# Order of the tensor engine's per-slot work on the shared `ps_y` bank in a fused cross-attention and routed-FFN kernel

A Trainium2 kernel in raw Bass, reviewed for correctness before it was run.

## The reference

~~~python
import numpy as np
import jax
import jax.numpy as jnp
def _softmax(x, axis=-1):
    return jax.nn.softmax(x, axis=axis)
def _gelu(x):
    return jax.nn.gelu(x, approximate=True)
def _silu(x):
    return jax.nn.silu(x)
def _sigmoid(x):
    return jax.nn.sigmoid(x)
def _layernorm(x, axis=-1, eps=1e-05):
    m = jnp.mean(x, axis=axis, keepdims=True)
    v = jnp.var(x, axis=axis, keepdims=True)
    return (x - m) / jnp.sqrt(v + eps)
def _scatter_add(tgt, idx, src, axis=0):
    return tgt.at[idx].add(src)
def _segment_sum(src, seg, n):
    return jax.ops.segment_sum(src, seg, n)
kernel_name = 'mk_xattn_ffn_d1_seqx_r4_ac5f2b'
def setup_inputs(seed: int=0):
    np.random.seed(seed)
    _w = jnp.asarray
    def _rec_inputs():
        import jax
        import jax.numpy as jnp
        _rk = jax.random.key(seed)
        x = -0.0002928 + 1 * jax.random.normal(jax.random.fold_in(_rk, 1), (128, 128, 256), jnp.float32)
        _lenS = 128 - jax.random.randint(jax.random.fold_in(_rk, 7), (128,), 0, max(1, 128 // 4) + 1, jnp.int32)
        _lenS2 = 128 - jax.random.randint(jax.random.fold_in(_rk, 8), (128,), 0, max(1, 128 // 4) + 1, jnp.int32)
        _ctx_1024P = jax.random.normal(jax.random.fold_in(_rk, 11), (128, 16, 256), jnp.float32)
        _ctx_1024c = jax.random.dirichlet(jax.random.fold_in(_rk, 511), 0.3 * jnp.ones((16,), jnp.float32), (128, 128))
        _ctx_1024t = jnp.einsum('bsk,bkd->bsd', _ctx_1024c, _ctx_1024P)
        _ctx_1024t = _ctx_1024t * jax.lax.rsqrt(jnp.mean(jnp.square(_ctx_1024t)) + 1e-12) * 0.953939
        ctx_1024 = -1.39393e-06 + 0.999914 * (_ctx_1024t + 0.3 * jax.random.normal(jax.random.fold_in(_rk, 611), (128, 128, 256), jnp.float32))
        return (x, ctx_1024)
    x, ctx_1024 = _rec_inputs()
    def _L0_xattn_setup():
        import jax, jax.numpy as jnp
        import numpy as np
        import math
        B, T, E, H = (2, 512, 256, 16)
        D = E // H
        key = jax.random.key(seed)
        ks = jax.random.split(key, 8)
        s = 1.0 / math.sqrt(E)
        return {'input': jax.random.normal(ks[0], (B, T, E), jnp.float32), 'encoded_features': jax.random.normal(ks[1], (B, T, E), jnp.float32), 'Wq': jax.random.normal(ks[2], (E, E), jnp.float32) * s, 'bq': jnp.zeros((E,), jnp.float32), 'Wkv': jax.random.normal(ks[3], (E, 2 * E), jnp.float32) * s, 'bkv': jnp.zeros((2 * E,), jnp.float32), 'Wo': jax.random.normal(ks[4], (E, E), jnp.float32) * s, 'bo': jnp.zeros((E,), jnp.float32)}
    _L0_xattn_all = _L0_xattn_setup()
    _L0_xattn_in = {k: v for k, v in _L0_xattn_all.items() if k in ('Wq', 'bq', 'Wkv', 'bkv', 'Wo', 'bo')}
    del _L0_xattn_all
    def _L0_ffn_setup():
        import jax, jax.numpy as jnp
        import numpy as np
        CAPACITY_RATIO = 0.75
        key = jax.random.key(seed)
        k1, k2, k3 = jax.random.split(key, 3)
        B, L, D = (4, 2048, 256)
        x = jax.random.normal(k1, (B, L, D), dtype=jnp.float32)
        w_router = jax.random.normal(k2, (D,), dtype=jnp.float32) * 0.02
        w_block = jax.random.normal(k3, (D, D), dtype=jnp.float32) * 0.02
        return {'x': x, 'w_router': w_router, 'w_block': w_block}
    _L0_ffn_all = _L0_ffn_setup()
    _L0_ffn_in = {k: v for k, v in _L0_ffn_all.items() if k in ('w_router', 'w_block')}
    del _L0_ffn_all
    return {'x': x, 'ctx_1024': ctx_1024, 'L0_xattn_Wq': _L0_xattn_in['Wq'], 'L0_xattn_bq': _L0_xattn_in['bq'], 'L0_xattn_Wkv': _L0_xattn_in['Wkv'], 'L0_xattn_bkv': _L0_xattn_in['bkv'], 'L0_xattn_Wo': _L0_xattn_in['Wo'], 'L0_xattn_bo': _L0_xattn_in['bo'], 'L0_ffn_w_router': _L0_ffn_in['w_router'], 'L0_ffn_w_block': _L0_ffn_in['w_block']}
def reference(x, ctx_1024, L0_xattn_Wq, L0_xattn_bq, L0_xattn_Wkv, L0_xattn_bkv, L0_xattn_Wo, L0_xattn_bo, L0_ffn_w_router, L0_ffn_w_block):
    import jax
    import jax.numpy as jnp
    def _L0_xattn_ref(input, encoded_features, Wq, bq, Wkv, bkv, Wo, bo):
        import jax, jax.numpy as jnp
        import numpy as np
        import math
        B, T, E, H = (2, 512, 256, 16)
        D = E // H
        b, tq, _ = input.shape
        tk = encoded_features.shape[1]
        q = (input @ Wq + bq).reshape(b, tq, H, D).transpose(0, 2, 1, 3)
        kv = (encoded_features @ Wkv + bkv).reshape(b, tk, 2, H, D).transpose(2, 0, 3, 1, 4)
        k, v = (kv[0], kv[1])
        scores = jnp.einsum('bhqd,bhkd->bhqk', q, k) / math.sqrt(D)
        attn = jax.nn.softmax(scores, axis=2)
        out = jnp.einsum('bhqk,bhkd->bhqd', attn, v)
        out = out.transpose(0, 2, 1, 3).reshape(b, tq, H * D)
        return out @ Wo + bo
    def _L0_ffn_ref(x, w_router, w_block):
        import jax, jax.numpy as jnp
        import numpy as np
        CAPACITY_RATIO = 0.75
        B, L, D = x.shape
        k = max(1, int(L * CAPACITY_RATIO))
        scores = jnp.einsum('bld,d->bl', x, w_router)
        _, top_idx = jax.lax.top_k(scores, k)
        selected = jnp.take_along_axis(x, top_idx[:, :, None], axis=1)
        processed = jax.nn.gelu(jnp.einsum('bkd,de->bke', selected, w_block))
        batch_idx = jnp.arange(B)[:, None]
        out = x.at[batch_idx, top_idx].set(processed)
        return out
    x = x + _L0_xattn_ref(_layernorm(x, axis=-1), ctx_1024, L0_xattn_Wq, L0_xattn_bq, L0_xattn_Wkv, L0_xattn_bkv, L0_xattn_Wo, L0_xattn_bo)
    x = x + _L0_ffn_ref(_layernorm(x, axis=-1), L0_ffn_w_router, L0_ffn_w_block)
    return x
_drawn_inputs = setup_inputs
def setup_inputs(seed=0):
    import zlib
    import numpy as np
    out = dict(_drawn_inputs(seed))
    spreads = {'L0_xattn_bq': (0.0, 0.1), 'L0_xattn_bkv': (0.0, 0.1), 'L0_xattn_bo': (0.0, 0.1)}
    factors = {}
    for name, (base, spread) in spreads.items():
        noise = np.random.default_rng([zlib.crc32(name.encode()), seed]).standard_normal(out[name].shape)
        drawn = base * np.exp(spread * noise) if base else spread * noise
        out[name] = jnp.asarray(drawn.astype(out[name].dtype))
    for name, factor in factors.items():
        out[name] = (out[name] * factor).astype(out[name].dtype)
    return out
~~~

## The kernel before

This version failed with a data race:

~~~text
PsumBankConflict: PSUM bank conflict (core 0): Activation READ(ps_y) and the earlier PE WRITE(ps_y) both use PSUM bank 5, partitions 0-31, and nothing orders them: the earlier instruction is PE instruction #663 and engine Activation is only synchronized with PE instructions through #662. Two engines may not access one 2048-byte PSUM bank within the same 32-partition quadrant at the same time, reads included and whether or not their bytes overlap (here partitions 0-7 on PE and 0-127 on Activation): the bank is one single-ported RAM per partition and the hardware does not arbitrate. On trn2 the NEFF runs to completion and NRT reports TRAINIUM_NC_ERROR_TYPE_PSUM_COLLISION (NRT_EXEC_COMPLETED_WITH_ERR, code 1004), a colliding read can return corrupted data and a colliding Activation or DVE write is mostly dropped; measured for every pairing of a PE write, an Activation read or write and a DVE read or write in one block, clean across quadrants and across banks. Order the two with a semaphore wait, or put them on different banks. (neuron-cc's scheduler fences such pairs, in a pass concourse does not run; Tile serializes the accesses to each PSUM bank.)
Prior Instruction I-1138 :  PE Matmult out=[dt.float32@ps_y_set+256:[[512, 8], [1, 128]]] in=[dt.float32@ident_set:[[128, 128], [1, 128]], dt.float32@z_sb_set+256:[[4128, 128], [258, 8]]] start_tensor_calc=True stop_tensor_calc=True is_transpose=True tile_size=(128, 32) tile_position=(0, 0)  update:S[score_mm]+=8
[cut]
~~~

~~~python
from contextlib import ExitStack
import concourse.bass as bass
from concourse import mybir
def cross_attention_routed_ffn(
    nc: bass.Bass,
    x: bass.AP,
    ctx_in: bass.AP,
    w_q: bass.AP,
    b_q: bass.AP,
    w_kv: bass.AP,
    b_kv: bass.AP,
    w_o: bass.AP,
    b_o: bass.AP,
    w_router: bass.AP,
    w_block: bass.AP,
    out: bass.AP,
):
    f32 = mybir.dt.float32
    f32r = mybir.dt.float32r
    ALU = mybir.AluOpType
    ACT = mybir.ActivationFunctionType
    AX = mybir.AxisListType
    B, T, E = x.shape
    H = 16
    D = E // H
    P = 128
    C = E // P
    J = 4
    KEEP = int(T * 0.75)
    DROP = T - KEEP
    EPS = 1e-5
    LOWEST = -3.4028234663852886e38
    SCALE = 1.0 / D ** 0.5
    assert T == P and E == C * P and B % 16 == 0 and DROP % 8 == 0
    BODY = 16
    GROUP = 8
    DVE_SUMS = 1
    ZW = E + 2
    ctx = ExitStack()
    with ctx:
        def sb(name, shape, dt=f32):
            return ctx.enter_context(nc.sbuf_tensor(name, shape, dt))
        def sem(name):
            return ctx.enter_context(nc.semaphore(name))
        x_sb = sb("x_sb", [P, 8, E])
        c_sb = sb("c_sb", [P, 8, E])
        xb_sb = sb("xb_sb", [P, 8, E])
        xhat = sb("xhat", [P, 2, E])
        t_hi = sb("t_hi", [P, 4, 2, C, 2 * T], f32r)
        t_lo = sb("t_lo", [P, 4, 2, C, 2 * T], f32r)
        q_raw = sb("q_raw", [P, C, 2, T])
        q_eo = sb("q_eo", [P, 2, C, 2, 2, T])
        k_sb = sb("k_sb", [P, 2, C, 2 * T])
        v_sb = sb("v_sb", [P, 2, E])
        v_pad = sb("v_pad", [P, 2, H // 2, 2, 2 * D])
        e_sb = sb("e_sb", [P, 2, J, C, 2, T])
        o_hi = sb("o_hi", [P, 2, E], f32r)
        o_lo = sb("o_lo", [P, 2, E], f32r)
        x1_sb = sb("x1_sb", [P, 4, E])
        y_sb = sb("y_sb", [P, 16, E])
        y_hi = sb("y_hi", [P, 2, E], f32r)
        y_lo = sb("y_lo", [P, 2, E], f32r)
        z_sb = sb("z_sb", [P, 16, ZW])
        s_sb = sb("s_sb", [P, 16, E])
        w_hi = {n: sb(f"w_{n}_hi", [P, C, ZW if n == "z" else E], f32r) for n in "qkvoz"}
        w_lo = {n: sb(f"w_{n}_lo", [P, C, ZW if n == "z" else E], f32r) for n in "qkvoz"}
        bq_sb = sb("bq_sb", [P, C])
        bk_sb = sb("bk_sb", [P, C])
        bv_sb = sb("bv_sb", [P, E])
        bo_sb = sb("bo_sb", [P, E])
        ident = sb("ident", [P, P])
        head_mask = sb("head_mask", [P, 2])
        eps_sb = sb("eps_sb", [P, 1])
        minus_half = sb("minus_half", [P, 1])
        st1 = sb("st1", [P, 2, 6])
        mv1 = sb("mv1", [P, 4, 2])
        ve1 = sb("ve1", [P, 4])
        rstd1 = sb("rstd1", [P, 4])
        st2 = sb("st2", [P, 2, 6])
        mv2 = sb("mv2", [P, 4, 2])
        ve2 = sb("ve2", [P, 4])
        rstd2 = sb("rstd2", [P, 4])
        neg_max = sb("neg_max", [P, 2, H])
        sums = sb("sums", [P, 2, H])
        recip = sb("recip", [P, 2, H])
        fence_sb = sb("fence_sb", [1, 3])
        cand = sb("cand", [GROUP, T])
        top8 = sb("top8", [GROUP, 8])
        keep_row = sb("keep_row", [GROUP, T])
        keep_col = sb("keep_col", [P, 2, GROUP])
        raw = e_sb[:, :, :, :, :, :].rearrange("p a b c d e -> p (a b c d e)")
        raw_w, at = {}, 0
        for n in "qkvoz":
            width = ZW if n == "z" else E
            raw_w[n] = raw[:, at:at + C * width].rearrange("p (c e) -> p c e", c=C)
            at += C * width
        ps_s = ctx.enter_context(nc.psum_tensor("ps_s", [P, J, C, 2, T], f32))
        ps_a = ctx.enter_context(nc.psum_tensor("ps_a", [P, 512], f32))
        ps_y = ctx.enter_context(nc.psum_tensor("ps_y", [P, 512], f32))
        ps_attn, ps_proj = ps_a[:, 0:E], ps_a[:, E:2 * E]
        ps_vy = ps_y[:, 0:E]
        ps_cand, ps_keep = ps_y[0:GROUP, E:E + T], ps_y[:, E + T:E + T + GROUP]
        ps_t = ctx.enter_context(nc.psum_tensor("ps_t", [P, 512], f32))
        ps_q = ctx.enter_context(nc.psum_tensor("ps_q", [P, 512], f32))
        x_in = [sem(f"x_in{i}") for i in range(8)]
        c_in = [sem(f"c_in{i}") for i in range(8)]
        stored = [sem(f"stored{i}") for i in range(4)]
        w_in = sem("w_in")
        const_ready = sem("const_ready")
        mask_step = sem("mask_step")
        v_pad_zero = sem("v_pad_zero")
        parity_ready = sem("parity_ready")
        head_mask_ready = sem("head_mask_ready")
        w_hi_ready = sem("w_hi_ready")
        w_lo_ready = sem("w_lo_ready")
        st1_ready, mv1_ready, ve1_ready, rstd1_ready = sem("st1_r"), sem("mv1_r"), sem("ve1_r"), sem("rstd1_r")
        st2_ready, mv2_ready, ve2_ready, rstd2_ready = sem("st2_r"), sem("mv2_r"), sem("ve2_r"), sem("rstd2_r")
        xhat_ready = sem("xhat_ready")
        xb_ready = sem("xb_ready")
        t_mm = sem("t_mm")
        t_hi_ready = sem("t_hi_ready")
        t_lo_ready = sem("t_lo_ready")
        q_mm = sem("q_mm")
        q_raw_ready = sem("q_raw_ready")
        q_eo_ready = sem("q_eo_ready")
        k_mm = sem("k_mm")
        k_ready = sem("k_ready")
        s_mm = [sem(f"s_mm{j}") for j in range(J)]
        max_ready = [sem(f"max_ready{j}") for j in range(J)]
        exp_ready = [sem(f"exp_ready{j}") for j in range(J)]
        sum_ready = sem("sum_ready")
        recip_ready = sem("recip_ready")
        v_mm = sem("v_mm")
        v_ready = sem("v_ready")
        v_pad_ready = sem("v_pad_ready")
        a_mm = sem("a_mm")
        o_hi_ready = sem("o_hi_ready")
        o_lo_ready = sem("o_lo_ready")
        o_mm = sem("o_mm")
        x1_ready = sem("x1_ready")
        y_ready = sem("y_ready")
        y_mm = sem("y_mm")
        y_hi_ready = sem("y_hi_ready")
        y_lo_ready = sem("y_lo_ready")
        z_mm = sem("z_mm")
        z_ready = sem("z_ready")
        s_ready = sem("s_ready")
        gelu_ready = sem("gelu_ready")
        d_ready = sem("d_ready")
        score_mm = sem("score_mm")
        cand_ready = sem("cand_ready")
        top_found = sem("top_found")
        top_dropped = sem("top_dropped")
        keep_row_ready = sem("keep_row_ready")
        keep_mm = sem("keep_mm")
        keep_col_ready = sem("keep_col_ready")
        final_ready = sem("final_ready")
        block = ctx.enter_context(nc.Block())
        class Slot:
            def __init__(self, eng, i, u, values):
                self.eng, self.i, self.u, self.values = eng, i, u, values
            def has(self, lag, count=1):
                if not isinstance(self.i, int):
                    return True
                b = BODY * self.i + self.u + lag
                return 0 <= b and b + count <= B
            def rows(self, dram, lag, count):
                b = self.u + lag
                view = dram.rearrange("(n b) t e -> n t b e", b=BODY)
                return view[self.i + b // BODY, :, b % BODY:b % BODY + count, :]
            def wait(self, semaphore, lag):
                k = self.u + lag + 1
                self.wait_value(semaphore, k)
            def wait_value(self, semaphore, k):
                if isinstance(self.i, int):
                    if BODY * self.i + k > 0:
                        self.eng.wait_ge(semaphore, min(BODY * self.i + k, B))
                    return
                assert BODY + k > 0
                if k not in self.values:
                    self.values[k] = self.eng.snap(self.i * BODY + k)
                self.eng.wait_ge(semaphore, self.values[k])
            def wait_dma(self, sems, lag, per):
                b = self.u + lag
                semaphore = sems[(b // per) % len(sems)]
                self.wait_value(semaphore, 16 * (b // 16) + 16)
        def run(eng, slot, first, last):
            n = B // BODY
            for u in range(first, BODY):
                slot(Slot(eng, 0, u, {}))
            with eng.Fori(1, n - 1) as i:
                values = {}
                for u in range(BODY):
                    slot(Slot(eng, i, u, values))
            for u in range(last - (n - 1) * BODY):
                slot(Slot(eng, n - 1, u, {}))
        def group_at(s, phase, lag):
            return s.u % GROUP == phase and s.has(-lag, GROUP)
        FIRST, LAST = -6, B + 10
        @block.sync
        def _(sp):
            for n, src in (("q", w_q), ("k", w_kv[:, 0:E]), ("v", w_kv[:, E:2 * E]), ("o", w_o)):
                sp.dma_start(raw_w[n], src.rearrange("(c p) e -> p c e", p=P)).then_inc(w_in, 16)
            sp.dma_start(raw_w["z"][:, :, 0:E], w_block.rearrange("(c p) e -> p c e", p=P)).then_inc(w_in, 16)
            with nc.allow_non_contiguous_dma(reason="vectors of 256 elements, once"):
                sp.dma_start(raw_w["z"][:, :, E:E + 1], w_router.rearrange("(c p a) -> p c a", p=P, a=1)).then_inc(w_in, 16)
                sp.dma_start(bq_sb[:, :], b_q.rearrange("(c p) -> p c", p=P)).then_inc(w_in, 16)
                sp.dma_start(bk_sb[:, :], b_kv[0:E].rearrange("(c p) -> p c", p=P)).then_inc(w_in, 16)
            sp.dma_start(bv_sb[:, :], b_kv[E:2 * E].rearrange("(a e) -> a e", a=1).to_broadcast([P, E])).then_inc(w_in, 16)
            sp.dma_start(bo_sb[:, :], b_o.rearrange("(a e) -> a e", a=1).to_broadcast([P, E])).then_inc(w_in, 16)
            def slot(s):
                if s.u % 2 == 0 and s.has(10):
                    s.wait(xhat_ready, 3)
                    s.wait(xb_ready, 3)
                    s.wait(t_mm, 3)
                    r = (s.u + 10) % 8
                    n = ((s.u + 10) // 2) % 8
                    sp.dma_start(x_sb[:, r:r + 2, :], s.rows(x, 10, 2)).then_inc(x_in[n], 16)
                    sp.dma_start(c_sb[:, r:r + 2, :], s.rows(ctx_in, 10, 2)).then_inc(c_in[n], 16)
                for phase, lag in ((0, 16), (2, 14)):
                    if s.u % GROUP == phase and s.has(-lag, 4):
                        s.wait(final_ready, 3 - lag)
                        r = (s.u - lag) % 16
                        sp.dma_start(s.rows(out, -lag, 4),
                                     s_sb[:, r:r + 4, :]).then_inc(stored[(r // 4) % 4], 16)
            run(sp, slot, -10, LAST + 3)
            for n in range(4):
                sp.wait_ge(stored[n], B)
        @block.tensor
        def _(pe):
            pe.wait_ge(const_ready, 1)
            pe.wait_ge(w_hi_ready, 1)
            pe.wait_ge(w_lo_ready, 1)
            def three_terms(dst, lhs, rhs):
                terms = [(a, b) for a, b in ((0, 0), (1, 0), (0, 1))]
                for c in range(C):
                    for n, (a, b) in enumerate(terms):
                        last = nc.tensor.matmul(dst, lhs(a, c), rhs(b, c), start=(c == 0 and n == 0),
                                                stop=(c == C - 1 and n == len(terms) - 1))
                return last
            def scores(s, j):
                if not s.has(0):
                    return
                r2, h = (s.u // 2) % 2, s.u % 2
                if j == 0 and h == 0:
                    s.wait(q_eo_ready, 1)
                    s.wait(k_ready, 1)
                s.wait(exp_ready[j], -1)
                rows = slice(32 * j, 32 * j + 32)
                for c in range(C):
                    mm = nc.tensor.matmul(ps_s[:, j, c, :, :], k_sb[rows, r2, c, h * T:(h + 1) * T],
                                          q_eo[rows, r2, c, h, :, :], start=True, stop=True)
                mm.then_inc(s_mm[j], 1)
            def transpose_inputs(s):
                if not s.has(4):
                    return
                s.wait(xhat_ready, 4)
                if s.u % 2 == 0:
                    s.wait_dma(c_in, 4, 2)
                s.wait(t_lo_ready, 3)
                s.wait(z_ready, -4)
                for kind in range(2):
                    for c in range(C):
                        src = (xhat[:, s.u % 2, c * P:(c + 1) * P] if kind == 0
                               else c_sb[:, (s.u + 4) % 8, c * P:(c + 1) * P])
                        n = kind * C + c
                        mm = nc.tensor.transpose(ps_t[:, n * T:(n + 1) * T], src, ident[:, :])
                mm.then_inc(t_mm, 1)
            def values(s):
                if not s.has(0):
                    return
                s.wait(y_lo_ready, -3)
                if group_at(s, 3, 11):
                    s.wait(cand_ready, -4)
                if group_at(s, 6, 14):
                    s.wait(keep_col_ready, -7)
                pair, h = (s.u // 2) % 4, s.u % 2
                three_terms(ps_vy,
                            lambda a, c: (t_hi, t_lo)[a][:, pair, 1, c, h * T:(h + 1) * T],
                            lambda a, c: (w_hi, w_lo)[a]["v"][:, c, :]).then_inc(v_mm, 1)
            def block_product(s):
                if not s.has(-3):
                    return
                s.wait(y_lo_ready, -3)
                s.wait(t_lo_ready, 4)
                three_terms(ps_t[:, 0:ZW],
                            lambda a, c: (y_hi, y_lo)[a][:, (s.u - 3) % 2, c * T:(c + 1) * T],
                            lambda a, c: (w_hi, w_lo)[a]["z"][:, c, :]).then_inc(z_mm, 1)
            def attention(s):
                if not s.has(-1):
                    return
                r = (s.u - 1) % 2
                s.wait(v_pad_ready, -1)
                s.wait(x1_ready, -2)
                for c in range(C):
                    for par in range(2):
                        for j in range(J):
                            mm = nc.tensor.matmul(ps_attn[32 * j:32 * j + 32, c * T:(c + 1) * T],
                                                  v_pad[:, r, c * J + j, par, :], e_sb[:, r, j, c, par, :],
                                                  start=(par == 0), stop=(par == 1))
                mm.then_inc(a_mm, 1)
            def queries_or_keys(s):
                kind, lag = (0, 3) if s.u % 2 == 1 else (1, 2)
                if not s.has(lag):
                    return
                pair = ((s.u + lag) // 2) % 4
                if kind == 0:
                    s.wait(t_lo_ready, 4)
                    s.wait(k_ready, 2)
                else:
                    s.wait(q_raw_ready, 3)
                w = "qk"[kind]
                for m in range(C):
                    mm = three_terms(ps_q[:, m * 2 * T:(m + 1) * 2 * T],
                                     lambda a, c: (w_hi, w_lo)[a][w][:, c, m * P:(m + 1) * P],
                                     lambda a, c: (t_hi, t_lo)[a][:, pair, kind, c, :])
                mm.then_inc((q_mm, k_mm)[kind], 2)
            def projection(s):
                if not s.has(-1):
                    return
                s.wait(o_lo_ready, -1)
                three_terms(ps_proj,
                            lambda a, c: (o_hi, o_lo)[a][:, (s.u - 1) % 2, c * T:(c + 1) * T],
                            lambda a, c: (w_hi, w_lo)[a]["o"][:, c, :]).then_inc(o_mm, 1)
            def transpose_y(s):
                if not s.has(-2):
                    return
                s.wait(y_ready, -2)
                s.wait(v_ready, 0)
                for c in range(C):
                    mm = nc.tensor.transpose(ps_vy[:, c * T:(c + 1) * T], y_sb[:, (s.u - 2) % 16, c * P:(c + 1) * P], ident[:, :])
                mm.then_inc(y_mm, 1)
            def router(s):
                if group_at(s, 2, 10):
                    s.wait(z_ready, -3)
                    s.wait(v_ready, 0)
                    r = (s.u - 10) % 16
                    nc.tensor.transpose(ps_cand, z_sb[:, r:r + GROUP, E], ident[:, :]).then_inc(score_mm, 8)
                if group_at(s, 5, 13):
                    s.wait(keep_row_ready, -6)
                    s.wait(v_ready, 0)
                    nc.tensor.transpose(ps_keep, keep_row[:, :], ident[0:GROUP, 0:GROUP]).then_inc(keep_mm, 8)
            def slot(s):
                scores(s, 0)
                transpose_inputs(s)
                scores(s, 1)
                values(s)
                scores(s, 2)
                block_product(s)
                attention(s)
                scores(s, 3)
                queries_or_keys(s)
                transpose_y(s)
                router(s)
                projection(s)
            run(pe, slot, FIRST, LAST)
        @block.scalar
        def _(act):
            act.wait_ge(w_in, 160)
            act.wait_ge(const_ready, 1)
            for n in "qkvoz":
                last = nc.scalar.copy(w_hi[n][:, :, :], raw_w[n])
            last.then_inc(w_hi_ready, 1)
            act.wait_ge(w_lo_ready, 1)
            def exps(s, j):
                if not s.has(0):
                    return
                r = s.u % 2
                s.wait(max_ready[j], 0)
                if j == 0:
                    s.wait(a_mm, -2)
                    s.wait(recip_ready, -2)
                for c in range(C):
                    for par in range(2):
                        h = c * 2 * J + 2 * j + par
                        extra = {} if j < DVE_SUMS else {"accum_out": sums[:, r, h:h + 1]}
                        last = nc.scalar.activation(e_sb[:, r, j, c, par, :], ps_s[:, j, c, par, :], ACT.Exp,
                                                    bias=neg_max[:, r, h:h + 1], **extra)
                last.then_inc(exp_ready[j], 1)
            def y_high(s):
                if s.has(-3):
                    s.wait(y_mm, -3)
                    s.wait(z_mm, -5)
                    nc.scalar.copy(y_hi[:, (s.u - 3) % 2, :], ps_vy).then_inc(y_hi_ready, 1)
            def inputs_high(s):
                if s.has(4):
                    s.wait(t_mm, 4)
                    s.wait(v_mm, -4)
                    pair, h = ((s.u + 4) // 2) % 4, s.u % 2
                    nc.scalar.copy(t_hi[:, pair, :, :, h * T:(h + 1) * T].rearrange("p k c t -> p (k c) t"),
                                   ps_t[:, :].rearrange("p (n t) -> p n t", t=T)).then_inc(t_hi_ready, 1)
            def keys(s):
                if s.u % 2 == 1 and s.has(1):
                    s.wait(k_mm, 2)
                    s.wait(s_mm[J - 1], -2)
                    for c in range(C):
                        last = nc.scalar.activation(k_sb[:, ((s.u + 1) // 2) % 2, c, :], ps_q[:, c * 2 * T:(c + 1) * 2 * T],
                                                    ACT.Identity, bias=bk_sb[:, c:c + 1])
                    last.then_inc(k_ready, 2)
            def attention_high(s):
                if s.has(-1):
                    s.wait(a_mm, -1)
                    s.wait(o_mm, -3)
                    nc.scalar.copy(o_hi[:, (s.u - 1) % 2, :], ps_attn).then_inc(o_hi_ready, 1)
            def product_copy(s):
                if s.has(-3):
                    s.wait(z_mm, -3)
                    s.wait(final_ready, -16)
                    nc.scalar.copy(z_sb[:, (s.u - 3) % 16, :], ps_t[:, 0:ZW]).then_inc(z_ready, 1)
            def gelu(s):
                if group_at(s, 3, 11):
                    s.wait(z_ready, -4)
                    r = (s.u - 11) % 16
                    z = z_sb[:, r:r + GROUP, 0:E]
                    nc.scalar.activation(z, z, ACT.Gelu_apprx_tanh).then_inc(gelu_ready, 8)
            def slot(s):
                y_high(s)
                keys(s)
                inputs_high(s)
                if group_at(s, 3, 11):
                    gelu(s)
                    attention_high(s)
                    exps(s, 0)
                    exps(s, 1)
                    exps(s, 2)
                    product_copy(s)
                    exps(s, 3)
                else:
                    exps(s, 0)
                    exps(s, 1)
                    exps(s, 2)
                    attention_high(s)
                    product_copy(s)
                    exps(s, 3)
            run(act, slot, FIRST, LAST)
        @block.vector
        def _(dve):
            nc.vector.memset(v_pad[:, :, :, :, :], 0.0).then_inc(v_pad_zero, 1)
            dve.wait_ge(const_ready, 1)
            nc.vector.tensor_reduce(head_mask[:, :], ident[:, :].rearrange("p (g q d) -> p q g d", q=2, d=D), AX.XY,
                                    ALU.add).then_inc(parity_ready, 1)
            dve.wait_ge(parity_ready, 1)
            nc.vector.tensor_scalar(head_mask[:, :], head_mask[:, :], SCALE, None, ALU.mult).then_inc(head_mask_ready, 1)
            dve.wait_ge(w_hi_ready, 1)
            for n in "qkvoz":
                last = nc.vector.tensor_tensor(w_lo[n][:, :, :], raw_w[n], w_hi[n][:, :, :].bitcast(f32), ALU.subtract)
            last.then_inc(w_lo_ready, 1)
            def maxima(s, j):
                if not s.has(0):
                    return
                s.wait(s_mm[j], 0)
                nc.vector.tensor_reduce(neg_max[:, s.u % 2, :].rearrange("p (c j q) -> p j c q", c=C, j=J)[:, j, :, :],
                                        ps_s[:, j, :, :, :], AX.X, ALU.max, negate=True).then_inc(max_ready[j], 1)
            def residual(s):
                if s.has(-2):
                    s.wait(o_mm, -2)
                    s.wait(xb_ready, -2)
                    s.wait(s_ready, -6)
                    nc.vector.tensor_tensor(x1_sb[:, (s.u - 2) % 4, :], ps_proj, xb_sb[:, (s.u - 2) % 8, :],
                                            ALU.add).then_inc(x1_ready, 1)
            def stats2(s):
                if s.has(-2):
                    s.wait(x1_ready, -2)
                    nc.vector.bn_stats(st2[:, (s.u - 2) % 2, :], x1_sb[:, (s.u - 2) % 4, :]).then_inc(st2_ready, 1)
            def aggregate2(s):
                if s.has(-2):
                    s.wait(st2_ready, -2)
                    fence(1)
                    nc.vector.bn_aggr(mv2[:, (s.u - 2) % 4, :], st2[:, (s.u - 2) % 2, :]).then_inc(mv2_ready, 1)
            def norm2(s):
                if s.has(-2):
                    r = (s.u - 2) % 4
                    s.wait(rstd2_ready, -2)
                    s.wait(d_ready, -16)
                    s.wait(s_ready, -16)
                    nc.vector.tensor_scalar(y_sb[:, (s.u - 2) % 16, :], x1_sb[:, r, :], mv2[:, r, 0:1], rstd2[:, r:r + 1],
                                            ALU.subtract, ALU.mult).then_inc(y_ready, 1)
            def stats1(s):
                if s.has(6):
                    if s.u % 2 == 0:
                        s.wait_dma(x_in, 6, 2)
                    nc.vector.bn_stats(st1[:, s.u % 2, :], x_sb[:, (s.u + 6) % 8, :]).then_inc(st1_ready, 1)
            def aggregate1(s):
                if s.has(6):
                    s.wait(st1_ready, 6)
                    fence(0)
                    nc.vector.bn_aggr(mv1[:, (s.u + 6) % 4, :], st1[:, s.u % 2, :]).then_inc(mv1_ready, 1)
            def norm1(s):
                if s.has(5):
                    r = (s.u + 5) % 4
                    s.wait(rstd1_ready, 5)
                    s.wait(t_mm, 3)
                    nc.vector.tensor_scalar(xhat[:, (s.u + 5) % 2, :], x_sb[:, (s.u + 5) % 8, :], mv1[:, r, 0:1],
                                            rstd1[:, r:r + 1], ALU.subtract, ALU.mult).then_inc(xhat_ready, 1)
            def inverse_sums(s):
                if s.has(-1):
                    s.wait(exp_ready[J - 1], -1)
                    s.wait(sum_ready, -1)
                    s.wait(v_pad_ready, -3)
                    nc.vector.reciprocal(recip[:, (s.u - 1) % 2, :], sums[:, (s.u - 1) % 2, :]).then_inc(recip_ready, 1)
            def dve_sums(s):
                if s.has(0):
                    s.wait(exp_ready[DVE_SUMS - 1], 0)
                    nc.vector.tensor_reduce(
                        sums[:, s.u % 2, :].rearrange("p (c j q) -> p j c q", c=C, j=J)[:, 0:DVE_SUMS, :, :],
                        e_sb[:, s.u % 2, 0:DVE_SUMS, :, :, :], AX.X, ALU.add).then_inc(sum_ready, 1)
            def inputs_low(s):
                if s.has(4):
                    pair, h = ((s.u + 4) // 2) % 4, s.u % 2
                    s.wait(t_hi_ready, 4)
                    part = (slice(None), pair, slice(None), slice(None), slice(h * T, (h + 1) * T))
                    nc.vector.tensor_tensor(t_lo[part].rearrange("p k c t -> p (k c) t"),
                                            ps_t[:, :].rearrange("p (n t) -> p n t", t=T),
                                            t_hi[part].rearrange("p k c t -> p (k c) t").bitcast(f32),
                                            ALU.subtract).then_inc(t_lo_ready, 1)
            def y_low(s):
                if s.has(-3):
                    s.wait(y_hi_ready, -3)
                    nc.vector.tensor_tensor(y_lo[:, (s.u - 3) % 2, :], ps_vy, y_hi[:, (s.u - 3) % 2, :].bitcast(f32),
                                            ALU.subtract).then_inc(y_lo_ready, 1)
            def attention_low(s):
                if s.has(-1):
                    s.wait(o_hi_ready, -1)
                    nc.vector.tensor_tensor(o_lo[:, (s.u - 1) % 2, :], ps_attn, o_hi[:, (s.u - 1) % 2, :].bitcast(f32),
                                            ALU.subtract).then_inc(o_lo_ready, 1)
            def queries(s):
                if s.u % 2 == 0 and s.has(2):
                    s.wait(q_mm, 3)
                    s.wait(q_eo_ready, 1)
                    nc.vector.tensor_tensor(q_raw[:, :, :, :].rearrange("p c b t -> p c (b t)"),
                                            ps_q[:, :].rearrange("p (c t) -> p c t", c=C),
                                            bq_sb[:, :].rearrange("p (c a) -> p c a", a=1).to_broadcast([P, C, 2 * T]),
                                            ALU.add).then_inc(q_raw_ready, 2)
            def values(s):
                if s.has(0):
                    s.wait(v_mm, 0)
                    s.wait(v_pad_ready, -2)
                    nc.vector.tensor_tensor(v_sb[:, s.u % 2, :], ps_vy, bv_sb[:, :], ALU.add).then_inc(v_ready, 1)
            def fence(n):
                nc.vector.memset(fence_sb[:, n:n + 1], 0.0)
            def router(s, part):
                phase, lag = s.u % GROUP, s.u % GROUP + GROUP
                if phase not in (3, 4, 5, 6) or not s.has(-lag, GROUP):
                    return
                step = 4 * (phase - 3) + part
                if step == 0:
                    s.wait(score_mm, 7 - lag)
                    nc.vector.tensor_scalar(cand[:, :], ps_cand[:, ::-1], -1.0, None, ALU.mult).then_inc(cand_ready, 8)
                elif step <= 8:
                    rnd, replace = divmod(step - 1, 2)
                    if replace:
                        s.wait(top_found, 2 * rnd + 1 - lag)
                        fence(2)
                        nc.vector.match_replace(cand[:, :], top8[:, :], cand[:, :], LOWEST).then_inc(top_dropped, 2)
                    else:
                        if rnd == 0:
                            s.wait(cand_ready, 7 - lag)
                        else:
                            s.wait(top_dropped, 2 * rnd - 1 - lag)
                        fence(2)
                        nc.vector.max(top8[:, :], cand[:, :]).then_inc(top_found, 2)
                elif step == 9:
                    s.wait(top_dropped, 7 - lag)
                    s.wait(keep_mm, -1 - lag)
                    nc.vector.tensor_scalar(keep_row[:, ::-1], cand[:, :], LOWEST, None, ALU.is_gt).then_inc(keep_row_ready, 8)
                elif step == 12:
                    s.wait(keep_mm, 7 - lag)
                    nc.vector.tensor_copy(keep_col[:, ((s.u - lag) // 8) % 2, :], ps_keep).then_inc(keep_col_ready, 8)
            def final(s):
                for phase, lag in ((6, 14), (7, 13), (0, 12), (1, 11)):
                    if s.u % GROUP == phase and s.has(-lag, 2):
                        s.wait(d_ready, 1 - lag)
                        if phase == 6:
                            s.wait(keep_col_ready, 7 - lag)
                        for b in range(2):
                            k = s.u - lag + b
                            nc.vector.scalar_tensor_tensor(s_sb[:, k % 16, :], z_sb[:, k % 16, 0:E],
                                                           keep_col[:, (k // 8) % 2, k % 8:k % 8 + 1], s_sb[:, k % 16, :],
                                                           ALU.mult, ALU.add).then_inc(final_ready, 1)
            def slot(s):
                residual(s)
                inverse_sums(s)
                y_low(s)
                router(s, 0)
                stats2(s)
                maxima(s, 0)
                aggregate2(s)
                inputs_low(s)
                maxima(s, 1)
                router(s, 1)
                values(s)
                norm1(s)
                maxima(s, 2)
                norm2(s)
                router(s, 2)
                stats1(s)
                queries(s)
                aggregate1(s)
                router(s, 3)
                dve_sums(s)
                attention_low(s)
                maxima(s, 3)
                final(s)
            run(dve, slot, FIRST, LAST)
        @block.gpsimd
        def _(pool):
            nc.gpsimd.memset(ident[:, :], 0.0).then_inc(mask_step, 1)
            nc.gpsimd.memset(eps_sb[:, :], EPS).then_inc(mask_step, 1)
            nc.gpsimd.memset(minus_half[:, :], -0.5).then_inc(mask_step, 1)
            nc.gpsimd.memset(raw_w["z"][:, :, E + 1:E + 2], 0.0).then_inc(mask_step, 1)
            pool.wait_ge(mask_step, 4)
            nc.gpsimd.affine_select(out=ident[:, :], in_=ident[:, :], compare_op=ALU.not_equal, fill=1.0, base=0,
                                    pattern=[[-1, P]], channel_multiplier=1).then_inc(const_ready, 1)
            pool.wait_ge(w_in, 160)
            pool.wait_ge(head_mask_ready, 1)
            pool.wait_ge(v_pad_zero, 1)
            def rstd(s, lag, mv, ve, dst, mv_ready, ve_ready, ready):
                r = (s.u + lag) % 4
                s.wait(mv_ready, lag)
                nc.gpsimd.tensor_tensor(ve[:, r:r + 1], mv[:, r, 1:2], eps_sb[:, :], ALU.add).then_inc(ve_ready, 1)
                s.wait(ve_ready, lag)
                nc.gpsimd.tensor_tensor(dst[:, r:r + 1], ve[:, r:r + 1], minus_half[:, :], ALU.pow).then_inc(ready, 1)
            def values_over_sums(s):
                if s.has(-1):
                    r = (s.u - 1) % 2
                    s.wait(recip_ready, -1)
                    s.wait(v_ready, -1)
                    s.wait(a_mm, -3)
                    for par in range(2):
                        src = v_sb[:, r, :].rearrange("p (g q d) -> p g q d", q=2, d=D)[:, :, par, :]
                        rec = recip[:, r, :].rearrange("p (g q a) -> p g q a", q=2, a=1)[:, :, par, :]
                        last = nc.gpsimd.tensor_tensor(v_pad[:, r, :, par, par * D:(par + 1) * D], src,
                                                       rec.to_broadcast([P, H // 2, D]), ALU.mult)
                    last.then_inc(v_pad_ready, 1)
            def residual_sum(s):
                if s.has(-3):
                    s.wait(y_ready, -3)
                    if (s.u - 3) % 4 == 0 and s.has(-19):
                        s.wait_dma(stored, -19, 4)
                    nc.gpsimd.tensor_tensor(s_sb[:, (s.u - 3) % 16, :], x1_sb[:, (s.u - 3) % 4, :], y_sb[:, (s.u - 3) % 16, :],
                                            ALU.add).then_inc(s_ready, 1)
            def queries_even_odd(s):
                if s.u % 2 == 0 and s.has(2):
                    s.wait(q_raw_ready, 3)
                    s.wait(s_mm[J - 1], -1)
                    for par in range(2):
                        last = nc.gpsimd.tensor_tensor(q_eo[:, ((s.u + 2) // 2) % 2, :, :, par, :], q_raw[:, :, :, :],
                                                       head_mask[:, par:par + 1].rearrange("p (a b c) -> p a b c", a=1, b=1).to_broadcast([P, C, 2, T]),
                                                       ALU.mult)
                    last.then_inc(q_eo_ready, 2)
            def input_and_bias(s):
                if s.has(3):
                    if s.u % 2 == 1:
                        s.wait_dma(x_in, 3, 2)
                    s.wait(x1_ready, -5)
                    nc.gpsimd.tensor_tensor(xb_sb[:, (s.u + 3) % 8, :], x_sb[:, (s.u + 3) % 8, :], bo_sb[:, :],
                                            ALU.add).then_inc(xb_ready, 1)
            def gelu_minus_y(s):
                for phase, lag in ((4, 12), (5, 11), (6, 10), (7, 9)):
                    if s.u % GROUP == phase and s.has(-lag, 2):
                        s.wait(gelu_ready, -phase - 1)
                        for b in range(2):
                            k = (s.u - lag + b) % 16
                            nc.gpsimd.tensor_tensor(z_sb[:, k, 0:E], z_sb[:, k, 0:E], y_sb[:, k, :], ALU.subtract).then_inc(d_ready, 1)
            def slot(s):
                values_over_sums(s)
                residual_sum(s)
                if s.has(-2):
                    rstd(s, -2, mv2, ve2, rstd2, mv2_ready, ve2_ready, rstd2_ready)
                gelu_minus_y(s)
                input_and_bias(s)
                if s.has(6):
                    rstd(s, 6, mv1, ve1, rstd1, mv1_ready, ve1_ready, rstd1_ready)
                queries_even_odd(s)
            run(pool, slot, FIRST, LAST)
_INS = ["x", "ctx_1024", "L0_xattn_Wq", "L0_xattn_bq", "L0_xattn_Wkv", "L0_xattn_bkv", "L0_xattn_Wo", "L0_xattn_bo",
        "L0_ffn_w_router", "L0_ffn_w_block"]
def kernel(**inputs):
    import numpy as _np
    import concourse.bacc as _bacc
    from concourse import mybir as _mybir
    from concourse.bass_utils import run_bass_kernel_spmd as _run
    nc = _bacc.Bacc("TRN2", target_bir_lowering=False, num_devices=1)
    arrays, args = {}, []
    for name in _INS:
        a = _np.ascontiguousarray(inputs[name])
        arrays[f"in_{name}"] = a
        args.append(nc.dram_tensor(f"in_{name}", a.shape, _mybir.dt.from_np(a.dtype), kind="ExternalInput").ap())
    shape = inputs["x"].shape
    args.append(nc.dram_tensor("out", shape, _mybir.dt.float32, kind="ExternalOutput").ap())
    cross_attention_routed_ffn(nc, *args)
    r = _run(nc, [arrays], core_ids=[0])
    return r.results[0]["out"]
~~~

## The change

The kernel software-pipelines 128 batches through layernorm, cross-attention, a second layernorm, a block product with GELU and a top-k router, with hand-written semaphores on five engines. One PSUM bank, `ps_y`, holds the value product, the transposed `y`, the router's candidate scores and the transposed keep mask. The change issues the router's two transposes ahead of the `y` transpose in each tensor-engine slot. The `y_mm` increment that the Scalar engine already waits for then also covers the router's writes to the bank.

~~~diff
--- before.py
+++ after.py
@@ -349,10 +349,10 @@
                 block_product(s)
                 attention(s)
                 scores(s, 3)
                 queries_or_keys(s)
+                router(s)
                 transpose_y(s)
-                router(s)
                 projection(s)
             run(pe, slot, FIRST, LAST)
         @block.scalar
         def _(act):
~~~

## The check

The check is the build for the chip, then a run in the instruction-level simulator with its race detector on. The run must end, and the outputs must be finite and agree with the reference within bounds. The ways it can end:

A. it passes
B. a data race: two accesses to the same memory (SBUF, PSUM or DRAM) that nothing orders, a PSUM bank conflict among them
C. a semaphore race: a wait that different increments can meet, or an increment or clear that is not ordered with a wait and can change what the wait sees
D. deadlock or hang: instructions wait on each other for ever, whether the build finds the cycle, the simulator stops, or the run times out
E. NaN or inf turns up in an output or on the way
F. wrong values: finite, but they differ from the reference by more than the check allows
G. a read of memory that was never written or still holds another tile's data, or an access out of bounds
H. the build refuses the kernel: no space, an operand or instruction that the hardware rules do not allow, or a check of the builder such as low-precision accumulation
I. the chip stops the program with an error

## The review, before the run

Below, b is the slot number and g is the first batch of a router group of 8.

**The reported conflict.** `y_high` reads `ps_vy` in slot b+1 after `s.wait(y_mm, -3)`, which `transpose_y` of slot b satisfies. In the old order `router(s)` wrote `ps_cand` (b=g+10) or `ps_keep` (b=g+13) after that increment, so nothing ordered it before the Scalar read. Now both writes precede the `y_mm` transposes in PE order. The wait covers them, and `y_low` inherits this through `y_hi_ready`.

**Bank 5, one full turn.**
- `values` on PE waits `y_lo_ready, -3`. That orders it after `y_low` on DVE and, through `y_hi_ready`, after `y_high`.
- DVE `values` waits `v_mm`. The router and `transpose_y` both wait `v_ready, 0`.
- `ps_cand` is read at b=g+11, after `y_low`, on `score_mm`. PE `values` in that slot waits `cand_ready, -4`, which is g+8.
- `ps_keep` is read at b=g+14 on `keep_mm`. PE `values` waits `keep_col_ready, -7`, again g+8.
- Scalar's next read needs a later `y_mm`, so the DVE reads of the bank meet no Scalar read.

**Tail, where PE `values` returns early (b ≥ 128).** `block_product` still waits `y_lo_ready, -3` for b=128 to 130, before the router and `transpose_y`. At b=130 the last `ps_cand` write has no `transpose_y` after it, but `y_high` at 131 is also absent. At b=133 the keep transpose waits `keep_row_ready`, which follows the `cand` read on DVE.

**Written bits.** `transpose_y` now starts after `ps_cand` is written and clears that bank's bits. The Trainium skill's PSUM page says only the bits are cleared and the data stays. Nothing accumulates onto `ps_cand` or `ps_keep`, and the value group is closed and read by then. The four packed transposes in `ps_t` rely on the same property.

**Deadlock from the new order (least trusted place).** PE now blocks in the router before `transpose_y`.
- At phase 2 it needs `z_ready` from `product_copy` of the same slot. That Scalar path needs `y_mm` from slot b-1, the scores for exps 0 to 2, `a_mm` and `z_mm`, all issued earlier on PE. DVE reaches `maxima(s, 2)` without `y_mm` of this slot.
- At phase 5 it needs `keep_row_ready`, step 9, DVE `router(s, 1)`. Before it come `inputs_low` and `maxima` 0 and 1, which depend only on earlier PE work.
- `y_ready` for `transpose_y` comes from `norm2` and does not depend on the router's PE output of that slot.

**Code the failed run had not reached.**
- `z_sb`: the PE read of column E waits `z_ready`. GELU writes only `0:E`. Reuse waits `final_ready, -16`, which covers batch b-19.
- `y_sb`: reuse waits `d_ready, -16` and `s_ready, -16`, covering batch b-18.
- `s_sb`: reuse waits `stored` for b-19. Each of the four semaphores reaches 8×16 = 128, matching the final wait.
- The store waits `final_ready` at b-12 or b-10, exactly the four batches it sends.
- `top_found` and `top_dropped` rise by 2 over four rounds, 8 per group, matching g+2·rnd+2. Four rounds drop 32 of 128.
- `final` at b=g+14 to g+17 ends at 137, inside `LAST` = 138.
- In-loop `has` returning True is sound for i from 1 to 6: the smallest batch reached is 0 and the largest is below 128.

**Other banks.** `ps_s` is guarded by `exp_ready`, `ps_a` by `x1_ready` and `o_lo_ready`, `ps_t` by `t_lo_ready` and `z_ready`, and `ps_q` by `q_raw_ready` and `k_ready`. All are unchanged.

**Numerics.** Softmax normalises over queries, as the reference does with `axis=2`. The q, k, v and o projections and the block product use three-term hi/lo splits. The reversed candidate row drops the higher index on ties. Residual risk is a keep-mask flip at a near tie.

Chances: A 86, B 5, C 1, D 3, E 1, F 3, G 0.5, H 0.3, I 0.2.

Forecast: A

## The result

The version passed the check.

## Why

The earlier run decides where the fault was. The report names `Activation READ(ps_y)` against a PE transpose with `out=[dt.float32@ps_y_set+256:[[512, 8], [1, 128]]]` and `update:S[score_mm]+=8`. That is the router's `ps_cand` write, and the reader is `y_high`, the only Scalar code that reads `ps_vy`. The Scalar engine was synchronized through PE #662 and the write was #663. This fits a router call placed directly after `transpose_y`.

**The reported pair.** `transpose_y` of slot b handles batch b-2. `y_high` of slot b+1 handles the same batch and waits `s.wait(y_mm, -3)`. With `router(s)` ahead of `transpose_y(s)`, the router's writes come earlier in PE order than the increment the Scalar engine waits for. No semaphore changed; an existing wait now covers more work. The same move covers the `ps_keep` write at phase 5. Whether that write would also have been reported before is not run.

**The pair the move newly exposes.** `score_mm` and `keep_mm` now rise before `transpose_y` of the same slot writes the bank. The DVE reads of `ps_cand` and `ps_keep` can therefore no longer rely on those two waits alone. What orders them is the waits of earlier DVE instructions in the same slot. `residual` comes first and waits `s.wait(o_mm, -2)`, which `projection` of the slot before satisfies, and `projection` follows `transpose_y` on PE. `y_low` gives a second path:
- In slot g+11, `y_low(s)` precedes `router(s, 0)`. `y_low` waits `s.wait(y_hi_ready, -3)`, batch g+8, which follows `y_mm` from the `transpose_y` of slot g+10.
- In slot g+14 the same chain runs through batch g+11 and the `transpose_y` of slot g+13.

Calling `router(s, 0)` between `residual(s)` and `y_low(s)` on DVE would still leave the read behind `transpose_y`, but unordered against the Scalar read in `y_high` of the same slot, a bank conflict of the same kind. That is a reading of the code, not run.

**PE's next write to the bank.** `values` on PE waits `s.wait(cand_ready, -4)` at phase 3 and `s.wait(keep_col_ready, -7)` at phase 6. Both ask for g+8, the value after the group's increment of 8. Without them the value product could start while DVE was reading.

**The tail.** For b=128 to 130 PE `values` returns early, but `block_product` still waits `s.wait(y_lo_ready, -3)`. The last `transpose_y` is in slot 129, so no `transpose_y` follows the writes at b=130 and b=133 that the DVE reads of them could race with.

**Data kept under a cleared bank.** `transpose_y` now starts between the router's write and its read, and its start clears written-bits across the bank. The Trainium skill's page "PSUM — Partial Sum Buffer" states that such a start clears bits and leaves the bytes. Nothing accumulates onto `ps_cand` or `ps_keep`.

**No cycle.** PE now waits in the router before `transpose_y`. At phase 2 it needs `z_ready` of the same slot's `product_copy`, which depends on scores, `block_product` and `attention` issued earlier. At phase 5 it needs `keep_row_ready` from DVE `router(s, 1)`, which precedes `norm2` and needs no `y_mm` of that slot.

The pass does not show which of these orderings were close to failing, nor how near the router's keep mask came to a tie. No run isolates the DVE order or the tail.

## On a chip

The simulator pass does not settle the router on a chip: a score close to the keep threshold could move to the other side, turning a small error into a whole row's difference. The bank ordering rests on semaphores and program order in the code, so it should not depend on timing. Nothing shown is a run on a chip.

## The review in hindsight

The forecast was right. The deciding step was "Now both writes precede the `y_mm` transposes in PE order", joined to the slot count that put `y_high` of slot b+1 behind the `transpose_y` of slot b. Working the new PE waits at phases 2 and 5 back to earlier work closed the deadlock question, and the tail was counted rather than assumed.

One place was left thin. For `ps_cand` the review says it "is read at b=g+11, after `y_low`, on `score_mm`", and for `ps_keep` only that it "is read at b=g+14 on `keep_mm`". It does not say that the move takes `transpose_y` out of the cover of these two semaphores, so that the waits of earlier DVE instructions, `residual` on `o_mm` and `y_low` on `y_hi_ready`, now order both reads behind it. That pair is new with the change and deserved its own count beside the deadlock that was named least trusted.

## What to carry to other kernels

When two writes of one engine to a shared PSUM bank change places, list every semaphore that either of them increments. The write that moves earlier becomes covered by the other's semaphore, and the write left later drops out of the first one's cover, so check the readers of both. Ask of each reader which wait, or which earlier instruction of its own engine, now stands behind the last write to the bank. A bank conflict counts even where the bytes are disjoint, as the earlier report shows: the write starts at `ps_y_set+256`, while the Scalar read is of `ps_y[:, 0:E]` with E = 256.
